# A change to a kernel

A Trainium2 kernel in raw Bass. Each change is traced through the code before it is run; then its result is given, and at the end why.

## The inputs

From the reference program:

~~~python
kernel_name = 'mk_conv_preact_d1_conv_nchw384_r2_6287c4'
_drawn_inputs = setup_inputs
def setup_inputs(seed: int=0):
    np.random.seed(seed)
    _w = jnp.asarray
    def _rec_inputs():
        import jax
        import jax.numpy as jnp
        _gk = jax.random.key(seed)
        x = -0.0001538 + 1 * jax.random.normal(jax.random.fold_in(_gk, 1), (16, 192, 32, 32), jnp.float32)
        return x
    x = _rec_inputs()
    def _L0_conv_setup():
        import jax, jax.numpy as jnp
        import numpy as np
        DIM = 192
        DIM_HEAD = 32
        NUM_HEAD = DIM // DIM_HEAD
        SCALE = DIM_HEAD ** (-0.5)
        key = jax.random.key(seed)
        k1, k2, k3, k4 = jax.random.split(key, 4)
        x = jax.random.normal(k1, (16, DIM, 32, 32), dtype=jnp.float32)
        qkv_w = jax.random.normal(k2, (3 * DIM, DIM), dtype=jnp.float32) * DIM ** (-0.5)
        proj_w = jax.random.normal(k3, (DIM, DIM), dtype=jnp.float32) * DIM ** (-0.5)
        proj_b = jax.random.normal(k4, (DIM,), dtype=jnp.float32) * 0.01
        return {'x': x, 'qkv_w': qkv_w, 'proj_w': proj_w, 'proj_b': proj_b}
    _L0_conv_all = _L0_conv_setup()
    _L0_conv_in = {k: v for k, v in _L0_conv_all.items() if k in ('qkv_w', 'proj_w', 'proj_b')}
    del _L0_conv_all
    return {'x': x, 'L0_conv_qkv_w': _L0_conv_in['qkv_w'], 'L0_conv_proj_w': _L0_conv_in['proj_w'], 'L0_conv_proj_b': _L0_conv_in['proj_b']}
def setup_inputs(seed=0):
    import zlib
    import numpy as np
    out = dict(_drawn_inputs(seed))
    spreads = {}
    factors = {'L0_conv_proj_b': 6.007}
    for name, (base, spread) in spreads.items():
        noise = np.random.default_rng([zlib.crc32(name.encode()), seed]).standard_normal(out[name].shape)
        drawn = base * np.exp(spread * noise) if base else spread * noise
        out[name] = jnp.asarray(drawn.astype(out[name].dtype))
    for name, factor in factors.items():
        out[name] = (out[name] * factor).astype(out[name].dtype)
    return out
~~~

## The kernel

This version passes the check below.

~~~python
from contextlib import ExitStack
from math import sqrt
import numpy as np
import concourse.bass as bass
from concourse import mybir
F32 = mybir.dt.float32
F16 = mybir.dt.float16
ALU = mybir.AluOpType
ACT = mybir.ActivationFunctionType
AX_X = mybir.AxisListType.X
BATCH = 16
C = 192
H = W = 32
N = H * W
HEADS = 6
D = C // HEADS
GROUPS = 32
GROUP = C // GROUPS
EPS = 1e-5
SCALE = D ** -0.5
P = 128
HALF = 512
HALVES = N // HALF
TILES = N // P
PAIRS = HEADS // 2
SLOTS = PAIRS * TILES
CB = C - P
SCORE_UNITS = 4
SCORE_BANKS = 2
MAX_BANKS = 3
MAX_UNITS = SCORE_UNITS * SLOTS // MAX_BANKS
RING = 4
PAIR_RING = 4
OM = C // 2
STACK = 3 * D
SHIFTED = STACK + 2
SHIFT = 2.0 ** 15
LIMIT = 8192.0
XHAT_MAX = sqrt(GROUP * N)
PROJ_LIMIT = 64.0
LEAD = 12
SHIFT_SLOTS = {5: 1, 13: 2, 21: 0}
STATS_AT = ((16, 1), (16, 3), (17, 1), (17, 3))
AGGREGATE_AT = (20, 2)
MEAN_SLOT, VAR_SLOT = 0, 2
XHAT_AT = ((3, 3), (4, 1), (5, 3), (6, 1), (6, 3), (7, 3), (9, 1), (9, 3))
XLO_SLOTS = (8, 10)
QK_FIRST_SLOTS = (12, 13, 14, 15, 16, 17)
QK_SECOND_SLOTS = (17, 19, 22)
V_SECOND_SLOTS = (14, 15, 18, 20)
V_SLOTS = (7, 8, 11, 14)
QK_SLOTS = (12, 16, 19)
QK_LATE_SLOTS = (3, 4, 6)
PROJ_SLOTS = (17, 18, 20, 22)
EXTRA_SLOTS = (*SHIFT_SLOTS, MEAN_SLOT, VAR_SLOT, *V_SLOTS, *QK_SLOTS, *QK_LATE_SLOTS, *PROJ_SLOTS)
assert len(set(EXTRA_SLOTS)) == len(EXTRA_SLOTS)
STACK_SLOTS = {7: 0, 9: 1, 11: 2}
LOAD_SLOT = 10
PAIR = 2
PAIR_COUNTED = PAIR + 3
PAIRS_A_HEAD = TILES // PAIR
HEADS_TAKEN = TILES
SUMS_TAKEN = TILES + 4
SUMS_SPREAD = TILES + 5
INVERTED = TILES + 6
INV_SPREAD = TILES + 7
DIVIDED = TILES + 11
MOVED = (23, 22, 22)
COUNT_UNIT, HEADS_UNIT, SUMS_UNIT = 3, 2, 3
STATS = 9
XHAT = 8
LO = 2
MOVE = 16
ATTN_MOVES = 4
STACK_MOVES = 6
class Step:
    def __init__(self, b, at, extras):
        self.b = b
        self.parity = at % 2
        self.attend = 0 <= at < BATCH
        self.follow = 0 <= at + 1 < BATCH
        self.project_in = 0 <= at + 2 < BATCH
        self.take_stats = 0 <= at + 3 < BATCH
        self.tail = 0 <= at - 1 < BATCH
        self.qk_slots = {-2: QK_FIRST_SLOTS, -1: QK_SECOND_SLOTS}.get(at, QK_SLOTS)
        self.v_slots = V_SECOND_SLOTS if at == -1 else V_SLOTS
        self.late = at >= 0 and self.follow
        self.extras = extras
    def extra(self, s):
        if s in SHIFT_SLOTS and (self.follow if SHIFT_SLOTS[s] == 0 else self.attend):
            return "shift", SHIFT_SLOTS[s]
        if self.project_in and s in (MEAN_SLOT, VAR_SLOT):
            return ("mean", 0) if s == MEAN_SLOT else ("var", 0)
        if self.follow and s in self.v_slots:
            return "v", self.v_slots.index(s)
        if self.project_in and s in self.qk_slots:
            return "qk", self.qk_slots.index(s)
        if self.late and s in QK_LATE_SLOTS:
            return "qk", len(QK_SLOTS) + QK_LATE_SLOTS.index(s)
        if self.tail and s in PROJ_SLOTS:
            return "proj", PROJ_SLOTS.index(s)
        return None
    def maxed(self, s):
        if s < SLOTS - LEAD:
            return (self.b, self.parity, s + LEAD) if self.attend else None
        return (self.b + 1, 1 - self.parity, s + LEAD - SLOTS) if self.follow else None
    def shifted(self, pair):
        return (self.b + 1, 1 - self.parity) if pair == 0 else (self.b, self.parity)
    def made(self, i):
        return (self.b + 2, self.parity) if i < len(self.qk_slots) else (self.b + 1, 1 - self.parity)
    def ordinal(self, slot):
        return self.extras + sum(self.extra(s) is not None for s in range(slot))
    def due(self, s, offset, every):
        at = s - offset
        if at % every == 0 and at >= 0 and self.attend:
            return [(self.b, self.parity, at // every)]
        if at % every == 0 and -SLOTS <= at < 0 and self.tail:
            return [(self.b - 1, 1 - self.parity, (at + SLOTS) // every)]
        return []
    def moved(self, s):
        return [x for p in range(PAIRS) for x in self.due(s, MOVED[p], TILES) if x[2] == p]
SPREAD = 4 * HALF // P
SETUP = 19
LOOP_FIRST, LOOP_END = 1, 13
def run_steps(eng, step):
    extras = 0
    for at in range(-3, LOOP_FIRST):
        st = Step(at, at, extras)
        step(st)
        extras = st.ordinal(SLOTS)
    per = Step(LOOP_FIRST, LOOP_FIRST, 0).ordinal(SLOTS)
    with eng.Fori(0, (LOOP_END - LOOP_FIRST) // 2) as i:
        for k in range(2):
            step(Step(2 * i + (LOOP_FIRST + k), LOOP_FIRST + k, 2 * per * i + (extras + per * k)))
    extras += per * (LOOP_END - LOOP_FIRST)
    for at in range(LOOP_END, BATCH + 1):
        st = Step(at, at, extras)
        step(st)
        extras = st.ordinal(SLOTS)
def due(count):
    return not isinstance(count, int) or count > 0
def group_norm_attention(nc, x, qkv_wT, proj_wT, proj_b, group_mean, identity, out):
    with ExitStack() as ctx:
        def sb(name, shape, dt):
            return ctx.enter_context(nc.sbuf_tensor(name, shape, dt))
        def psum(name, shape):
            return ctx.enter_context(nc.psum_tensor(name, shape, F32))
        def sem(name):
            return ctx.enter_context(nc.semaphore(name))
        scores_ps = psum("scores_ps", [P, SCORE_BANKS, HALF])
        max_ps = psum("max_ps", [P, MAX_BANKS, HALF])
        extra_ps = psum("extra_ps", [P, HALF])
        heads_ps = psum("heads_ps", [P, HALF])
        sums_ps = psum("sums_ps", [P, HALF])
        q_stack = sb("q_stack", [P, 2, HEADS, N], F16)
        k_stack = sb("k_stack", [P, 2, HEADS, N], F16)
        v_sb = sb("v_sb", [P, 2, TILES, C], F32)
        probs = sb("probs", [P, 2, RING, N], F32)
        prob_pairs = sb("prob_pairs", [P, 2, PAIR_RING, N], F32)
        xhat_a_hi = sb("xhat_a_hi", [P, 2, N], F16)
        xhat_a_lo = sb("xhat_a_lo", [P, 2, N], F16)
        xhat_b = sb("xhat_b", [P, 2, N], F16)
        xhat = sb("xhat", [P, 2, N], F32)
        x_sb = sb("x_sb", [P, 2, N], F32)
        qk_hi = sb("qk_hi", [P, 3, N], F16)
        qk_lo = sb("qk_lo", [P, 3, N], F16)
        heads_sb = sb("heads_sb", [P, 2, HALF], F32)
        sums_sb = sb("sums_sb", [P, HALF], F32)
        sums_spread = sb("sums_spread", [P, SPREAD], F32)
        inv_spread = sb("inv_spread", [P, SPREAD], F32)
        inv_rows = nc.dram_tensor("inv_rows", (4, HALF), F32, kind="Internal").ap()
        inv_sb = sb("inv_sb", [P, HALF], F32)
        heads_out = sb("heads_out", [P, HALF], F32)
        heads_hi = sb("heads_hi", [P, HALF], F16)
        heads_lo = sb("heads_lo", [P, HALF], F16)
        attn_a_hi = sb("attn_a_hi", [P, N], F16)
        attn_a_lo = sb("attn_a_lo", [P, N], F16)
        attn_b = sb("attn_b", [P, N], F16)
        x_res = sb("x_res", [OM, 2, N], F32)
        projected = sb("projected", [OM, 2, HALF], F32)
        w_f32 = prob_pairs[:, 0, 0:2, 0:3 * C]
        wp_f32 = prob_pairs[:, 0, 2:4, 0:C]
        w_abs = prob_pairs[:, 1, 0:2, 0:3 * C]
        wp_abs = prob_pairs[:, 1, 2:4, 0:C]
        w_hi = sb("w_hi", [P, 2, 3 * C], F16)
        w_lo = sb("w_lo", [P, 2, 3 * C], F16)
        wp_hi = sb("wp_hi", [P, 2, C], F16)
        wp_lo = sb("wp_lo", [P, 2, C], F16)
        bias = sb("bias", [OM, 2], F32)
        mean_a = sb("mean_a", [P, 2, P], F32)
        mean_b = sb("mean_b", [CB, 2, P], F32)
        ident = sb("ident", [P, P], F32)
        ones = sb("ones", [P, P], F32)
        l1_max = sb("l1_max", [P, 4], F32)
        unscale = sb("unscale", [P, 4], F32)
        rescale = sb("rescale", [P, 4], F32)
        proj_unscale = sb("proj_unscale", [P, 1], F32)
        exp_scale = sb("exp_scale", [P, 1], F32)
        half_stats = sb("half_stats", [P, 2, HALVES, 6], F32)
        chan_stats = sb("chan_stats", [P, 2, 2], F32)
        neg_mu = sb("neg_mu", [P, 2], F32)
        mu_off = sb("mu_off", [P, 2], F32)
        mu_off2 = sb("mu_off2", [P, 2], F32)
        chan_var = sb("chan_var", [P, 2], F32)
        var_eps = sb("var_eps", [P, 2], F32)
        minus_half = sb("minus_half", [P, 2], F32)
        rstd = sb("rstd", [P, 2], F32)
        neg_mu_rstd = sb("neg_mu_rstd", [P, 2], F32)
        half_max = sb("half_max", [P, 2, TILES, HALVES], F32)
        neg_max = sb("neg_max", [P, 2 * TILES], F32)
        shift_rows = sb("shift_rows", [2 * TILES, 2, P], F16)
        const_loaded = sem("const_loaded")
        setup = sem("setup")
        l1_ready = sem("l1_ready")
        shift_set = sem("shift_set")
        x_loaded = sem("x_loaded")
        stats_step = sem("stats_step")
        halves_seen = sem("halves_seen")
        rstd_step = sem("rstd_step")
        xhat_ready = sem("xhat_ready")
        xlo_ready = sem("xlo_ready")
        max_filled = [sem(f"max_filled{i}") for i in range(MAX_BANKS)]
        max_read = [sem(f"max_read{i}") for i in range(MAX_BANKS)]
        extra_filled = sem("extra_filled")
        extra_freed = sem("extra_freed")
        qk_hi_ready = sem("qk_hi_ready")
        stacked = [sem(f"stacked{p}") for p in range(PAIRS)]
        neg_max_ready = sem("neg_max_ready")
        shift_step = sem("shift_step")
        shift_moved = sem("shift_moved")
        scores_ready = sem("scores_ready")
        probs_ready = sem("probs_ready")
        pairs_added = sem("pairs_added")
        heads_done = sem("heads_done")
        sums_done = sem("sums_done")
        heads_taken = sem("heads_taken")
        sums_taken = sem("sums_taken")
        sums_spread_out = sem("sums_spread_out")
        inverted = sem("inverted")
        inv_gathered = sem("inv_gathered")
        inv_broadcast = sem("inv_broadcast")
        divided = sem("divided")
        heads_hi_ready = sem("heads_hi_ready")
        heads_lo_ready = sem("heads_lo_ready")
        proj_taken = sem("proj_taken")
        residual_added = sem("residual_added")
        attn_moved = sem("attn_moved")
        res_loaded = sem("res_loaded")
        y_stored = sem("y_stored")
        block = ctx.enter_context(nc.Block())
        @block.sync
        def _(sp):
            sp.dma_start(w_f32[:, 0, :], qkv_wT[0:P, :]).then_inc(const_loaded, MOVE)
            for r in range(2):
                sp.dma_start(w_f32[CB * r:CB * (r + 1), 1, :], qkv_wT[P:C, :]).then_inc(const_loaded, MOVE)
            sp.dma_start(wp_f32[:, 0, :], proj_wT[0:P, :]).then_inc(const_loaded, MOVE)
            for r in range(2):
                sp.dma_start(wp_f32[CB * r:CB * (r + 1), 1, :], proj_wT[P:C, :]).then_inc(const_loaded, MOVE)
            sp.dma_start(bias[:, :], proj_b).then_inc(const_loaded, MOVE)
            sp.dma_start(ident[:, :], identity).then_inc(const_loaded, MOVE)
            sp.dma_start(mean_a[:, 0, :], group_mean[0:P, 0:P]).then_inc(const_loaded, MOVE)
            sp.dma_start(mean_b[:, 0, :], group_mean[P:C, 0:P]).then_inc(const_loaded, MOVE)
            for r in range(2):
                to = slice(CB * r, CB * (r + 1))
                sp.dma_start(mean_a[:, 1, to], group_mean[0:P, P:C]).then_inc(const_loaded, MOVE)
                sp.dma_start(mean_b[:, 1, to], group_mean[P:C, P:C]).then_inc(const_loaded, MOVE)
            def load_x(j):
                sp.dma_start(x_sb[:, 0, :], x[j, 0:P, :]).then_inc(x_loaded, MOVE)
                for r in range(2):
                    sp.dma_start(x_sb[CB * r:CB * (r + 1), 1, :], x[j, P:C, :]).then_inc(x_loaded, MOVE)
            load_x(0)
            sp.sem_inc(y_stored, MOVE)
            def stack_pair(par, p):
                for stack, row, parts in ((q_stack, 2 * D * p, (qk_hi, qk_lo, qk_hi)),
                                          (k_stack, C + 2 * D * p, (qk_hi, qk_hi, qk_lo))):
                    for n, part in enumerate(parts):
                        sp.dma_start(stack[D * n:D * (n + 1), par, 2 * p:2 * p + 2, :],
                                     part[row % P:row % P + 2 * D, row // P, :]).then_inc(stacked[p], MOVE)
            def step(st):
                b = st.b
                for s in range(SLOTS):
                    if s == QK_FIRST_SLOTS[-1] + 1 and not st.follow and st.project_in:
                        sp.wait_ge(extra_freed, st.ordinal(s))
                        for p in range(PAIRS):
                            stack_pair(st.parity, p)
                    if s in STACK_SLOTS and st.late:
                        sp.wait_ge(extra_freed, st.ordinal(QK_LATE_SLOTS[-1]) + 1)
                        stack_pair(1 - st.parity, STACK_SLOTS[s])
                    if s > 0 and st.extra(s - 1) is not None and st.extra(s - 1)[0] == "shift":
                        p = st.extra(s - 1)[1]
                        j, par = st.shifted(p)
                        sp.wait_ge(shift_step, 2 * (PAIRS * j + p + 1))
                        for part in range(2):
                            sp.dma_start(q_stack[STACK + part:STACK + part + 1, par, 2 * p:2 * p + 2, :],
                                         shift_rows[:, part, :]).then_inc(shift_moved, MOVE)
                    for j, par, p in st.due(s, SUMS_SPREAD, TILES):
                        k = PAIRS * j + p
                        sp.wait_ge(sums_taken, k + 1)
                        sp.dma_start(sums_spread[:, :], sums_sb[0:P:D, :]
                                     ).then_inc(sums_spread_out, MOVE)
                    for j, par, p in st.due(s, INV_SPREAD, TILES):
                        k = PAIRS * j + p
                        sp.wait_ge(inverted, k + 1)
                        sp.dma_start(inv_rows[:, :].rearrange("g (q n) -> (g q) n", n=SPREAD),
                                     inv_spread[:, :]).then_inc(inv_gathered, MOVE)
                        sp.wait_ge(inv_gathered, MOVE * (k + 1))
                        sp.dma_start(inv_sb[:, :], inv_rows[:, :].unsqueeze(1).broadcast_to([4, D, HALF])
                                     ).then_inc(inv_broadcast, MOVE)
                    for j, par, p in st.moved(s):
                        if p == 0 and st.tail:
                            sp.wait_ge(residual_added, 4 * b)
                        else:
                            sp.wait_ge(heads_lo_ready, PAIRS * j + p + 1)
                        for half in range(HALVES):
                            n, rows = slice(HALF * half, HALF * (half + 1)), slice(2 * D * half, 2 * D * (half + 1))
                            for lo, (to, row) in enumerate((((attn_a_hi, 0), (attn_a_lo, 0)),
                                                            ((attn_a_hi, 2 * D), (attn_a_lo, 2 * D)),
                                                            ((attn_b, 0), (attn_b, 2 * D)))[p]):
                                sp.dma_start(to[row:row + 2 * D, n],
                                             (heads_hi, heads_lo)[lo][rows, :]).then_inc(attn_moved, MOVE)
                    if s == 4 and st.tail:
                        sp.wait_ge(y_stored, MOVE * b)
                        sp.dma_start(x_res[:, :, :],
                                     x[b - 1, :, :].rearrange("(t p) n -> p t n", p=OM)).then_inc(res_loaded, MOVE)
                    if s == LOAD_SLOT and st.project_in and not (isinstance(b, int) and b + 3 >= BATCH):
                        sp.wait_ge(xhat_ready, XHAT * (b + 3))
                        load_x(b + 3)
                    if s == SLOTS - 1 and st.tail:
                        sp.wait_ge(residual_added, 4 * b)
                        sp.dma_start(out[b - 1, :, :].rearrange("(t p) n -> p t n", p=OM),
                                     x_res[:, :, :]).then_inc(y_stored, MOVE)
            run_steps(sp, step)
            sp.wait_ge(y_stored, MOVE * (BATCH + 1))
        @block.tensor
        def _(pe):
            pe.wait_ge(setup, 5)
            for i in range(4):
                ps = extra_ps[:, 0:C] if i == 3 else (scores_ps[:, i, 0:C] if i < 2 else max_ps[:, 0, 0:C])
                w = (wp_abs[:, :, :] if i == 3 else w_abs[:, :, C * i:C * (i + 1)])
                pe.matmul(ps, ones[:, :], w[:, 0, :], start=True, stop=False)
                last = pe.matmul(ps, ones[0:CB, :], w[0:CB, 1, :], start=False, stop=True)
            last.then_inc(l1_ready, 1)
            def row_max(st, s, u):
                j, par, s = st.maxed(s)
                p, tile = divmod(s, TILES)
                a, half = divmod(u, 2)
                h = 2 * p + a
                turn, bank = divmod(SCORE_UNITS * s + u, MAX_BANKS)
                g = MAX_UNITS * j + turn
                if tile == 0 and u == 0:
                    pe.wait_ge(stacked[p], MOVE * STACK_MOVES * (j + 1))
                if due(g):
                    pe.wait_ge(max_read[bank], g)
                pe.matmul(max_ps[:, bank, :], q_stack[0:STACK, par, h, P * tile:P * (tile + 1)],
                          k_stack[0:STACK, par, h, HALF * half:HALF * (half + 1)],
                          start=True, stop=True).then_inc(max_filled[bank], 1)
            def fill(st, s, part):
                kind, i = st.extra(s)
                g = st.ordinal(s)
                if part == 0 and due(g):
                    pe.wait_ge(extra_freed, g)
                last = None
                if kind == "shift" and part == 0:
                    pe.wait_ge(neg_max_ready, PAIRS * st.shifted(i)[0] + i + 1)
                    last = pe.transpose(extra_ps[0:2 * TILES, 0:P], neg_max[:, :], ident[:, :])
                elif kind in ("mean", "var") and part == 0:
                    pe.wait_ge(stats_step, STATS * (st.b + 2) + (6 if kind == "mean" else 9))
                    for t in range(2):
                        per_chan = (chan_stats[:, 0, 0:1], chan_stats[0:CB, 1, 0:1]) if kind == "mean" else \
                            (chan_var[:, 0:1], chan_var[0:CB, 1:2])
                        pe.matmul(extra_ps[:, t:t + 1], mean_a[:, t, :], per_chan[0], start=True, stop=False)
                        last = pe.matmul(extra_ps[:, t:t + 1], mean_b[:, t, :], per_chan[1],
                                         start=False, stop=True)
                elif kind == "qk":
                    t, half = divmod(i, 2)
                    j, par = st.made(i)
                    if i == 0 and part == 0:
                        pe.wait_ge(xlo_ready, LO * (j + 1))
                    o, n = slice(P * t, P * (t + 1)), slice(HALF * half, HALF * (half + 1))
                    last = product(part, extra_ps[:, :], w_hi[:, :, o], w_lo[:, :, o], xhat_a_hi[:, par, n],
                                   xhat_a_lo[:, par, n], xhat_b[:, par, n])
                elif kind == "v":
                    par, o = 1 - st.parity, slice(2 * C, 3 * C)
                    n = slice(P * (2 * i + part), P * (2 * i + part + 1))
                    to = extra_ps[:, C * part:C * (part + 1)]
                    pe.matmul(to, xhat_a_hi[:, par, n], w_hi[:, 0, o], start=True, stop=False)
                    pe.matmul(to, xhat_a_hi[:, par, n], w_lo[:, 0, o], start=False, stop=False)
                    pe.matmul(to, xhat_a_lo[:, par, n], w_hi[:, 0, o], start=False, stop=False)
                    pe.matmul(to, xhat_b[:, par, n], w_hi[:, 1, o], start=False, stop=False)
                    second = pe.matmul(to, xhat_b[0:CB, par, n], w_lo[0:CB, 1, o], start=False, stop=True)
                    last = second if part == 1 else None
                elif kind == "proj":
                    t, half = divmod(i, 2)
                    if i == 0 and part == 0:
                        pe.wait_ge(attn_moved, MOVE * ATTN_MOVES * PAIRS * st.b)
                    o, n = slice(OM * t, OM * (t + 1)), slice(HALF * half, HALF * (half + 1))
                    last = product(part, extra_ps[0:OM, :], wp_hi[:, :, o], wp_lo[:, :, o], attn_a_hi[:, n],
                                   attn_a_lo[:, n], attn_b[:, n])
                if last is not None:
                    last.then_inc(extra_filled, 1)
            def product(part, to, hi, lo, a_hi, a_lo, b):
                if part == 0:
                    pe.matmul(to, hi[:, 0, :], a_hi, start=True, stop=False)
                    pe.matmul(to, lo[:, 0, :], a_hi, start=False, stop=False)
                    pe.matmul(to, hi[:, 0, :], a_lo, start=False, stop=False)
                    return None
                pe.matmul(to, hi[:, 1, :], b, start=False, stop=False)
                return pe.matmul(to, lo[0:CB, 1, :], b[0:CB, :], start=False, stop=True)
            def score(st, s, u):
                p, tile = divmod(s, TILES)
                a, half = divmod(u, 2)
                h, g = 2 * p + a, SCORE_UNITS * (SLOTS * st.b + s) + u
                if tile == 0 and u == 0:
                    pe.wait_ge(shift_moved, MOVE * 2 * (PAIRS * st.b + p + 1))
                if due(g - SCORE_BANKS + 1):
                    pe.wait_ge(probs_ready, g - SCORE_BANKS + 1)
                pe.matmul(scores_ps[:, u_bank(s, u), :],
                          k_stack[0:SHIFTED, st.parity, h, P * tile:P * (tile + 1)],
                          q_stack[0:SHIFTED, st.parity, h, HALF * half:HALF * (half + 1)],
                          start=True, stop=True).then_inc(scores_ready, 1)
            def weigh(b, par, s):
                p, tile = divmod(s, TILES)
                pe.wait_ge(probs_ready, SCORE_UNITS * (SLOTS * b + s + 1))
                if tile == 0 and due(PAIRS * b + p):
                    pe.wait_ge(heads_taken, PAIRS * b + p)
                for half in range(HALVES):
                    for a in range(2):
                        at, h = D * (2 * half + a), 2 * p + a
                        last = pe.matmul(heads_ps[at:at + D, :],
                                         v_sb[:, par, tile, D * h:D * (h + 1)],
                                         probs[:, a, s % RING, HALF * half:HALF * (half + 1)],
                                         start=(tile == 0), stop=(tile == TILES - 1))
                last.then_inc(heads_done, 1)
            def count(b, q):
                p, at_pair = divmod(q, PAIRS_A_HEAD)
                pe.wait_ge(pairs_added, 2 * (SLOTS // PAIR * b + q + 1))
                if at_pair == 0 and due(PAIRS * b + p):
                    pe.wait_ge(sums_taken, PAIRS * b + p)
                for half in range(HALVES):
                    for a in range(2):
                        at = D * (2 * half + a)
                        last = pe.matmul(sums_ps[at:at + D, :], ones[:, 0:D],
                                         prob_pairs[:, a, q % PAIR_RING, HALF * half:HALF * (half + 1)],
                                         start=(at_pair == 0), stop=(at_pair == PAIRS_A_HEAD - 1))
                last.then_inc(sums_done, 1)
            pe.wait_ge(setup, SETUP)
            pe.wait_ge(shift_set, 1)
            def step(st):
                for s in range(SLOTS):
                    for u in range(SCORE_UNITS):
                        if st.attend:
                            score(st, s, u)
                        if u == 1:
                            if s == 0 and st.tail:
                                weigh(st.b - 1, 1 - st.parity, SLOTS - 1)
                            elif s > 0 and st.attend:
                                weigh(st.b, st.parity, s - 1)
                        if u >= 2 and st.extra(s) is not None:
                            fill(st, s, u - 2)
                        if u == COUNT_UNIT:
                            for j, par, q in st.due(s, PAIR_COUNTED, PAIR):
                                count(j, q)
                        if st.maxed(s) is not None:
                            row_max(st, s, u)
            run_steps(pe, step)
        @block.scalar
        def _(act):
            def take(st, s):
                kind, i = s > 0 and st.extra(s - 1) or (None, 0)
                if kind in ("qk", "v", "proj"):
                    g = st.ordinal(s - 1)
                    act.wait_ge(extra_filled, g + 1)
                if kind == "qk":
                    t, half = divmod(i, 2)
                    if i == 0 and due(st.b + 2):
                        for p in range(PAIRS):
                            act.wait_ge(stacked[p], MOVE * STACK_MOVES * (st.b + 2))
                    nc.scalar.copy(qk_hi[:, t, HALF * half:HALF * (half + 1)],
                                   extra_ps[:, :]).then_inc(qk_hi_ready, 1)
                elif kind == "v":
                    nc.scalar.copy(v_sb[:, 1 - st.parity, 2 * i:2 * i + 2, :].rearrange("p t c -> p (t c)"),
                                   extra_ps[:, 0:2 * C]).then_inc(extra_freed, 1)
                elif kind == "proj":
                    if i >= 2:
                        act.wait_ge(residual_added, 4 * (st.b - 1) + i - 1)
                    elif i == 0:
                        act.wait_ge(res_loaded, MOVE * st.b)
                    nc.scalar.activation(projected[:, i % 2, :], extra_ps[0:OM, :], ACT.Identity,
                                         bias=bias[:, i // 2:i // 2 + 1], scale=proj_unscale[0:OM, 0:1]
                                         ).then_inc(extra_freed, 1)
            def split_heads(st, s):
                for j, par, p in st.due(s, DIVIDED + 1, TILES):
                    k = PAIRS * j + p
                    act.wait_ge(divided, k + 1)
                    if due(k):
                        act.wait_ge(attn_moved, MOVE * ATTN_MOVES * k)
                    nc.scalar.copy(heads_hi[:, :], heads_out[:, :]).then_inc(heads_hi_ready, 1)
            def normalise(st, k):
                t, hi, half = k // 4, k // 2 % 2, k % 2
                if k == 0:
                    act.wait_ge(rstd_step, 2 * (st.b + 3))
                    if due(st.b + 2):
                        act.wait_ge(xlo_ready, LO * (st.b + 2))
                n = slice(HALF * half, HALF * (half + 1))
                to = (xhat[:, t, n], (xhat_a_hi, xhat_b)[t][:, st.parity, n])[hi]
                nc.scalar.activation(to, x_sb[:, t, n], ACT.Identity, bias=neg_mu_rstd[:, t:t + 1],
                                     scale=rstd[:, t:t + 1]).then_inc(xhat_ready, 1)
            def copy_heads(st, s):
                for j, par, p in st.due(s, HEADS_TAKEN, TILES):
                    k = PAIRS * j + p
                    act.wait_ge(heads_done, TILES * (k + 1))
                    if due(k - 1):
                        act.wait_ge(divided, k - 1)
                    nc.scalar.copy(heads_sb[:, (par + p) % 2, :], heads_ps[:, :]).then_inc(heads_taken, 1)
            def copy_sums(st, s):
                for j, par, p in st.due(s, SUMS_TAKEN, TILES):
                    k = PAIRS * j + p
                    act.wait_ge(sums_done, PAIRS_A_HEAD * (k + 1))
                    if due(k):
                        act.wait_ge(sums_spread_out, MOVE * k)
                    nc.scalar.copy(sums_sb[:, :], sums_ps[:, :]).then_inc(sums_taken, 1)
            def between(st, s, u):
                if u == 1:
                    split_heads(st, s)
                if st.project_in and (s, u) in XHAT_AT:
                    normalise(st, XHAT_AT.index((s, u)))
                if u == HEADS_UNIT:
                    copy_heads(st, s)
                if u == SUMS_UNIT:
                    copy_sums(st, s)
            def step(st):
                for s in range(SLOTS):
                    take(st, s)
                    if st.attend:
                        for u in range(SCORE_UNITS):
                            a, half = divmod(u, 2)
                            g = SCORE_UNITS * (SLOTS * st.b + s) + u
                            if u == 0 and due(SLOTS * st.b + s - RING + 1):
                                act.wait_ge(heads_done, SLOTS * st.b + s - RING + 1)
                                act.wait_ge(pairs_added, 2 * (SLOTS // 2 * st.b + (s - RING) // 2 + 1))
                            act.wait_ge(scores_ready, g + 1)
                            nc.scalar.activation(probs[:, a, s % RING, HALF * half:HALF * (half + 1)],
                                                 scores_ps[:, u_bank(s, u), :], ACT.Exp,
                                                 scale=exp_scale[:, 0:1]).then_inc(probs_ready, 1)
                            between(st, s, u)
                    else:
                        for u in range(SCORE_UNITS):
                            between(st, s, u)
            run_steps(act, step)
        @block.gpsimd
        def _(pool):
            nc.gpsimd.memset(k_stack[STACK:SHIFTED, :, :, :], SHIFT).then_inc(shift_set, 1)
            def step(st):
                for s in range(SLOTS):
                    if st.project_in and s == VAR_SLOT:
                        pool.wait_ge(extra_freed, st.ordinal(s) + 1)
                        nc.gpsimd.tensor_tensor(rstd[:, :], var_eps[:, :], minus_half[:, :],
                                                ALU.pow).then_inc(rstd_step, 1)
                        pool.wait_ge(rstd_step, 2 * (st.b + 2) + 1)
                        nc.gpsimd.tensor_tensor(neg_mu_rstd[:, :], neg_mu[:, :], rstd[:, :],
                                                ALU.mult).then_inc(rstd_step, 1)
                    if st.project_in and s == XLO_SLOTS[0]:
                        pool.wait_ge(xhat_ready, XHAT * (st.b + 2) + XHAT // 2)
                        nc.gpsimd.tensor_tensor(xhat_a_lo[:, st.parity, :], xhat[:, 0, :],
                                                xhat_a_hi[:, st.parity, :], ALU.subtract).then_inc(xlo_ready, 1)
                    if st.project_in and s == XLO_SLOTS[1]:
                        pool.wait_ge(xhat_ready, XHAT * (st.b + 3))
                        if st.attend:
                            pool.wait_ge(pairs_added, 2 * (SLOTS // 2 * st.b + s // 2))
                        else:
                            pool.wait_ge(xlo_ready, 2 * (st.b + 2) + 1)
                        nc.gpsimd.tensor_tensor(xhat_b[CB:P, st.parity, :], xhat[CB:P, 1, :],
                                                xhat_b[CB:P, st.parity, :], ALU.subtract).then_inc(xlo_ready, 1)
                        pool.wait_ge(xlo_ready, 2 * (st.b + 3))
                    for j, par, p in st.due(s, DIVIDED, TILES):
                        k = PAIRS * j + p
                        pool.wait_ge(inv_broadcast, MOVE * (k + 1))
                        if due(k):
                            pool.wait_ge(heads_lo_ready, k)
                        nc.gpsimd.tensor_tensor(heads_out[:, :], heads_sb[:, (par + p) % 2, :], inv_sb[:, :],
                                                ALU.mult).then_inc(divided, 1)
                    for j, par, p in st.due(s, DIVIDED + 2, TILES):
                        k = PAIRS * j + p
                        pool.wait_ge(heads_hi_ready, k + 1)
                        nc.gpsimd.tensor_tensor(heads_lo[:, :], heads_out[:, :], heads_hi[:, :],
                                                ALU.subtract).then_inc(heads_lo_ready, 1)
                    if st.tail and s - 1 in PROJ_SLOTS:
                        i = PROJ_SLOTS.index(s - 1)
                        t, half = divmod(i, 2)
                        pool.wait_ge(extra_freed, st.ordinal(s - 1) + 1)
                        if i == 0:
                            pool.wait_ge(res_loaded, MOVE * st.b)
                        n = slice(HALF * half, HALF * (half + 1))
                        nc.gpsimd.tensor_tensor(x_res[:, t, n], projected[:, i % 2, :], x_res[:, t, n],
                                                ALU.add).then_inc(residual_added, 1)
                    if st.attend and s % 2 == 1:
                        j = s // 2
                        for a in range(2):
                            pool.wait_ge(probs_ready, SCORE_UNITS * (SLOTS * st.b + s) + 2 * (a + 1))
                            counted = SLOTS // PAIR * st.b + j - PAIR_RING + 1
                            if a == 0 and due(counted):
                                pool.wait_ge(sums_done, counted)
                            nc.gpsimd.tensor_tensor(prob_pairs[:, a, j % PAIR_RING, :],
                                                    probs[:, a, (s - 1) % RING, :],
                                                    probs[:, a, s % RING, :], ALU.add).then_inc(pairs_added, 1)
            run_steps(pool, step)
        @block.vector
        def _(dve):
            nc.vector.memset(minus_half[:, :], -0.5)
            nc.vector.memset(ones[:, :], 1.0).then_inc(setup, 1)
            dve.wait_ge(const_loaded, MOVE * 14)
            for t in range(2):
                for w, absolute in ((w_f32, w_abs), (wp_f32, wp_abs)):
                    nc.vector.scalar_tensor_tensor(out=absolute[:, t, :], in0=w[:, t, :], scalar=-1.0,
                                                   in1=w[:, t, :], op0=ALU.mult,
                                                   op1=ALU.max).then_inc(setup, 1)
            dve.wait_ge(l1_ready, 1)
            nc.vector.tensor_reduce(l1_max[:, 0:2], scores_ps[:, 0:2, 0:C], AX_X, ALU.max).then_inc(setup, 1)
            nc.vector.tensor_reduce(l1_max[:, 2:3], max_ps[:, 0, 0:C], AX_X, ALU.max).then_inc(setup, 1)
            nc.vector.tensor_reduce(l1_max[:, 3:4], extra_ps[:, 0:C], AX_X, ALU.max).then_inc(setup, 1)
            dve.wait_ge(setup, 8)
            nc.vector.tensor_scalar(unscale[:, 0:3], l1_max[:, 0:3], XHAT_MAX / LIMIT, 1e-30,
                                    ALU.mult, ALU.max).then_inc(setup, 1)
            nc.vector.tensor_scalar(unscale[:, 3:4], l1_max[:, 3:4], 1.0 / PROJ_LIMIT, 1e-30,
                                    ALU.mult, ALU.max).then_inc(setup, 1)
            dve.wait_ge(setup, 10)
            nc.vector.reciprocal(rescale[:, :], unscale[:, :]).then_inc(setup, 1)
            nc.vector.tensor_scalar(exp_scale[:, :], unscale[:, 0:1], unscale[:, 1:2], SCALE,
                                    ALU.mult, ALU.mult)
            nc.vector.tensor_scalar(proj_unscale[:, :], unscale[:, 2:3], unscale[:, 3:4], None, ALU.mult)
            dve.wait_ge(setup, 11)
            for i in range(3):
                sec = slice(C * i, C * (i + 1))
                nc.vector.tensor_scalar(w_f32[:, :, sec], w_f32[:, :, sec], rescale[:, i:i + 1], None,
                                        ALU.mult).then_inc(setup, 1)
            nc.vector.tensor_scalar(wp_f32[:, :, :], wp_f32[:, :, :], rescale[:, 3:4], None,
                                    ALU.mult).then_inc(setup, 1)
            dve.wait_ge(setup, 15)
            nc.vector.tensor_copy(w_hi[:, :, :], w_f32[:, :, :]).then_inc(setup, 1)
            nc.vector.tensor_copy(wp_hi[:, :, :], wp_f32[:, :, :]).then_inc(setup, 1)
            dve.wait_ge(setup, 17)
            nc.vector.tensor_tensor(w_lo[:, :, :], w_f32[:, :, :], w_hi[:, :, :], ALU.subtract).then_inc(setup, 1)
            nc.vector.tensor_tensor(wp_lo[:, :, :], wp_f32[:, :, :], wp_hi[:, :, :],
                                    ALU.subtract).then_inc(setup, 1)
            def half_statistics(st, n):
                t, half = divmod(n, 2)
                if n == 0:
                    dve.wait_ge(x_loaded, MOVE * 3 * (st.b + 4))
                nc.vector.bn_stats(half_stats[:, t, half, :],
                                   x_sb[:, t, HALF * half:HALF * (half + 1)]).then_inc(stats_step, 1)
            def statistics(st):
                dve.wait_ge(stats_step, STATS * (st.b + 3) + 4)
                dve.sem_inc(halves_seen, 1)
                for t in range(2):
                    nc.vector.bn_aggr(chan_stats[:, t, :],
                                      half_stats[:, t, :, :].rearrange("p a b -> p (a b)")).then_inc(stats_step, 1)
            def row_max(st, s, u):
                j, par, s = st.maxed(s)
                p, tile = divmod(s, TILES)
                a, half = divmod(u, 2)
                k = PAIRS * j + p
                turn, bank = divmod(SCORE_UNITS * s + u, MAX_BANKS)
                dve.wait_ge(max_filled[bank], MAX_UNITS * j + turn + 1)
                if tile == 0 and u == 0 and due(k):
                    dve.wait_ge(neg_max_ready, k)
                nc.vector.tensor_reduce(half_max[:, a, tile, half:half + 1], max_ps[:, bank, :], AX_X,
                                        ALU.max).then_inc(max_read[bank], 1)
            def read(st, s):
                kind, i = st.extra(s)
                g = st.ordinal(s)
                if kind == "shift":
                    k = PAIRS * st.shifted(i)[0] + i
                    dve.wait_ge(extra_filled, g + 1)
                    if due(k):
                        dve.wait_ge(shift_moved, MOVE * 2 * k)
                    turned = extra_ps[0:2 * TILES, 0:P]
                    nc.vector.tensor_scalar(shift_rows[:, 0, :], turned, 1.0 / SHIFT, None,
                                            ALU.mult).then_inc(shift_step, 1)
                    dve.wait_ge(shift_step, 2 * k + 1)
                    nc.vector.scalar_tensor_tensor(out=shift_rows[:, 1, :], in0=turned, scalar=1.0 / SHIFT,
                                                   in1=shift_rows[:, 0, :], op0=ALU.mult,
                                                   op1=ALU.subtract).then_inc(shift_step, 1)
                    dve.wait_ge(shift_step, 2 * k + 2)
                    dve.sem_inc(extra_freed, 1)
                elif kind == "mean":
                    j = st.b + 2
                    dve.wait_ge(extra_filled, g + 1)
                    nc.vector.tensor_tensor(mu_off[:, :], chan_stats[:, :, 0], extra_ps[:, 0:2],
                                            ALU.subtract).then_inc(stats_step, 1)
                    nc.vector.tensor_scalar(neg_mu[:, :], extra_ps[:, 0:2], -1.0, None,
                                            ALU.mult).then_inc(extra_freed, 1)
                    dve.wait_ge(stats_step, STATS * j + 7)
                    nc.vector.tensor_tensor(mu_off2[:, :], mu_off[:, :], mu_off[:, :],
                                            ALU.mult).then_inc(stats_step, 1)
                    dve.wait_ge(stats_step, STATS * j + 8)
                    nc.vector.tensor_tensor(chan_var[:, :], chan_stats[:, :, 1], mu_off2[:, :],
                                            ALU.add).then_inc(stats_step, 1)
                elif kind == "var":
                    dve.wait_ge(extra_filled, g + 1)
                    nc.vector.tensor_scalar(var_eps[:, :], extra_ps[:, 0:2], EPS, None,
                                            ALU.add).then_inc(extra_freed, 1)
                elif kind == "qk":
                    t, half = divmod(i, 2)
                    n = slice(HALF * half, HALF * (half + 1))
                    dve.wait_ge(qk_hi_ready, 6 * st.made(i)[0] + i + 1)
                    nc.vector.tensor_tensor(qk_lo[:, t, n], extra_ps[:, :], qk_hi[:, t, n],
                                            ALU.subtract).then_inc(extra_freed, 1)
            def step(st):
                for s in range(SLOTS):
                    for u in range(SCORE_UNITS):
                        if u == 0 and s > 0 and st.extra(s - 1) is not None:
                            read(st, s - 1)
                        if st.take_stats and (s, u) in STATS_AT:
                            half_statistics(st, STATS_AT.index((s, u)))
                        if st.take_stats and (s, u) == AGGREGATE_AT:
                            statistics(st)
                        if st.maxed(s) is not None:
                            row_max(st, s, u)
                    for j, par, p in st.due(s, INVERTED, TILES):
                        k = PAIRS * j + p
                        dve.wait_ge(sums_spread_out, MOVE * (k + 1))
                        if due(k):
                            dve.wait_ge(inv_gathered, MOVE * k)
                        nc.vector.reciprocal(inv_spread[:, :], sums_spread[:, :]).then_inc(inverted, 1)
                    if st.maxed(s) is not None and st.maxed(s)[2] % TILES == TILES - 1:
                        j, par, at = st.maxed(s)
                        for bank in range(MAX_BANKS):
                            dve.wait_ge(max_read[bank], MAX_UNITS * j
                                        + (SCORE_UNITS * (at + 1) - bank + MAX_BANKS - 1) // MAX_BANKS)
                        nc.vector.tensor_reduce(neg_max[:, :],
                                                half_max[:, :, :, :].rearrange("p a t h -> p (a t) h"),
                                                AX_X, ALU.max, negate=True).then_inc(neg_max_ready, 1)
            run_steps(dve, step)
def u_bank(s, u):
    return (SCORE_UNITS * s + u) % SCORE_BANKS
def kernel(x, L0_conv_qkv_w, L0_conv_proj_w, L0_conv_proj_b):
    import concourse.bacc as bacc
    from concourse.bass_utils import run_bass_kernel_spmd
    channel = np.arange(C) // GROUP
    paired = np.arange(C).reshape(PAIRS, 2, D).transpose(0, 2, 1).reshape(C)
    order = np.concatenate([paired, C + paired, np.arange(2 * C, 3 * C)])
    arrays = {
        "x": np.ascontiguousarray(x).reshape(BATCH, C, N),
        "qkv_wT": np.ascontiguousarray(np.asarray(L0_conv_qkv_w).T[:, order]),
        "proj_wT": np.ascontiguousarray(np.asarray(L0_conv_proj_w).T),
        "proj_b": np.ascontiguousarray(np.asarray(L0_conv_proj_b).reshape(2, OM).T),
        "group_mean": np.where(channel[:, None] == channel[None, :], np.float32(1.0 / GROUP), np.float32(0.0)),
        "identity": np.eye(P, dtype=np.float32),
    }
    nc = bacc.Bacc("TRN2", target_bir_lowering=False, num_devices=1)
    ins = [nc.dram_tensor(name, a.shape, mybir.dt.from_np(a.dtype), kind="ExternalInput").ap()
           for name, a in arrays.items()]
    out = nc.dram_tensor("out", (BATCH, C, N), F32, kind="ExternalOutput").ap()
    group_norm_attention(nc, *ins, out)
    r = run_bass_kernel_spmd(nc, [arrays], core_ids=[0])
    return r.results[0]["out"].reshape(BATCH, C, H, W)
~~~

## The check

Each version is built for the chip and then run in the instruction-level simulator with its race detector on. The run must end, and the outputs must be finite and agree with the reference within bounds. A version can fail by a data race, a semaphore race, a deadlock, NaN or inf, wrong values, a read of memory that it has not written, or a refusal by the build. The simulator fills memory that was never written with NaN and refuses most reads of bytes that still belong to an earlier tile.

## Change 1, to the kernel above

~~~diff
--- before.py
+++ after.py
@@ -59,6 +59,7 @@
 PAIR = 2
 PAIR_COUNTED = PAIR + 3
 PAIRS_A_HEAD = TILES // PAIR
+BIAS_SLOT = 9
 HEADS_TAKEN = TILES
 SUMS_TAKEN = TILES + 4
 SUMS_SPREAD = TILES + 5
@@ -177,7 +178,6 @@
         attn_a_lo = sb("attn_a_lo", [P, N], F16)
         attn_b = sb("attn_b", [P, N], F16)
         x_res = sb("x_res", [OM, 2, N], F32)
-        projected = sb("projected", [OM, 2, HALF], F32)
         w_f32 = prob_pairs[:, 0, 0:2, 0:3 * C]
         wp_f32 = prob_pairs[:, 0, 2:4, 0:C]
         w_abs = prob_pairs[:, 1, 0:2, 0:3 * C]
@@ -242,8 +242,8 @@
         divided = sem("divided")
         heads_hi_ready = sem("heads_hi_ready")
         heads_lo_ready = sem("heads_lo_ready")
-        proj_taken = sem("proj_taken")
-        residual_added = sem("residual_added")
+        res_seen = sem("res_seen")
+        res_biased = sem("res_biased")
         attn_moved = sem("attn_moved")
         res_loaded = sem("res_loaded")
         y_stored = sem("y_stored")
@@ -308,7 +308,7 @@
                                      ).then_inc(inv_broadcast, MOVE)
                     for j, par, p in st.moved(s):
                         if p == 0 and st.tail:
-                            sp.wait_ge(residual_added, 4 * b)
+                            sp.wait_ge(extra_freed, st.ordinal(PROJ_SLOTS[-1]) + 1)
                         else:
                             sp.wait_ge(heads_lo_ready, PAIRS * j + p + 1)
                         for half in range(HALVES):
@@ -326,7 +326,7 @@
                         sp.wait_ge(xhat_ready, XHAT * (b + 3))
                         load_x(b + 3)
                     if s == SLOTS - 1 and st.tail:
-                        sp.wait_ge(residual_added, 4 * b)
+                        sp.wait_ge(extra_freed, st.ordinal(PROJ_SLOTS[-1]) + 1)
                         sp.dma_start(out[b - 1, :, :].rearrange("(t p) n -> p t n", p=OM),
                                      x_res[:, :, :]).then_inc(y_stored, MOVE)
             run_steps(sp, step)
@@ -387,7 +387,7 @@
                     pe.matmul(to, xhat_a_hi[:, par, n], w_lo[:, 0, o], start=False, stop=False)
                     pe.matmul(to, xhat_a_lo[:, par, n], w_hi[:, 0, o], start=False, stop=False)
                     pe.matmul(to, xhat_b[:, par, n], w_hi[:, 1, o], start=False, stop=False)
-                    second = pe.matmul(to, xhat_b[0:CB, par, n], w_lo[0:CB, 1, o], start=False, stop=True)
+                    second = pe.matmul(to, xhat_b[:, par, n], w_lo[:, 1, o], start=False, stop=True)
                     last = second if part == 1 else None
                 elif kind == "proj":
                     t, half = divmod(i, 2)
@@ -405,7 +405,7 @@
                     pe.matmul(to, hi[:, 0, :], a_lo, start=False, stop=False)
                     return None
                 pe.matmul(to, hi[:, 1, :], b, start=False, stop=False)
-                return pe.matmul(to, lo[0:CB, 1, :], b[0:CB, :], start=False, stop=True)
+                return pe.matmul(to, lo[:, 1, :], b, start=False, stop=True)
             def score(st, s, u):
                 p, tile = divmod(s, TILES)
                 a, half = divmod(u, 2)
@@ -467,7 +467,7 @@
         def _(act):
             def take(st, s):
                 kind, i = s > 0 and st.extra(s - 1) or (None, 0)
-                if kind in ("qk", "v", "proj"):
+                if kind in ("qk", "v"):
                     g = st.ordinal(s - 1)
                     act.wait_ge(extra_filled, g + 1)
                 if kind == "qk":
@@ -480,14 +480,6 @@
                 elif kind == "v":
                     nc.scalar.copy(v_sb[:, 1 - st.parity, 2 * i:2 * i + 2, :].rearrange("p t c -> p (t c)"),
                                    extra_ps[:, 0:2 * C]).then_inc(extra_freed, 1)
-                elif kind == "proj":
-                    if i >= 2:
-                        act.wait_ge(residual_added, 4 * (st.b - 1) + i - 1)
-                    elif i == 0:
-                        act.wait_ge(res_loaded, MOVE * st.b)
-                    nc.scalar.activation(projected[:, i % 2, :], extra_ps[0:OM, :], ACT.Identity,
-                                         bias=bias[:, i // 2:i // 2 + 1], scale=proj_unscale[0:OM, 0:1]
-                                         ).then_inc(extra_freed, 1)
             def split_heads(st, s):
                 for j, par, p in st.due(s, DIVIDED + 1, TILES):
                     k = PAIRS * j + p
@@ -584,15 +576,12 @@
                         pool.wait_ge(heads_hi_ready, k + 1)
                         nc.gpsimd.tensor_tensor(heads_lo[:, :], heads_out[:, :], heads_hi[:, :],
                                                 ALU.subtract).then_inc(heads_lo_ready, 1)
-                    if st.tail and s - 1 in PROJ_SLOTS:
-                        i = PROJ_SLOTS.index(s - 1)
-                        t, half = divmod(i, 2)
-                        pool.wait_ge(extra_freed, st.ordinal(s - 1) + 1)
-                        if i == 0:
-                            pool.wait_ge(res_loaded, MOVE * st.b)
-                        n = slice(HALF * half, HALF * (half + 1))
-                        nc.gpsimd.tensor_tensor(x_res[:, t, n], projected[:, i % 2, :], x_res[:, t, n],
-                                                ALU.add).then_inc(residual_added, 1)
+                    if st.tail and s == BIAS_SLOT:
+                        pool.wait_ge(res_loaded, MOVE * st.b)
+                        pool.sem_inc(res_seen, 1)
+                        for t in range(2):
+                            nc.gpsimd.tensor_scalar(x_res[:, t, :], x_res[:, t, :], bias[:, t:t + 1], None,
+                                                    ALU.add).then_inc(res_biased, 1)
                     if st.attend and s % 2 == 1:
                         j = s // 2
                         for a in range(2):
@@ -699,6 +688,15 @@
                     dve.wait_ge(extra_filled, g + 1)
                     nc.vector.tensor_scalar(var_eps[:, :], extra_ps[:, 0:2], EPS, None,
                                             ALU.add).then_inc(extra_freed, 1)
+                elif kind == "proj":
+                    t, half = divmod(i, 2)
+                    n = slice(HALF * half, HALF * (half + 1))
+                    if i == 0:
+                        dve.wait_ge(res_biased, 2 * st.b)
+                    dve.wait_ge(extra_filled, g + 1)
+                    nc.vector.scalar_tensor_tensor(out=x_res[:, t, n], in0=extra_ps[0:OM, :],
+                                                   scalar=proj_unscale[0:OM, 0:1], in1=x_res[:, t, n],
+                                                   op0=ALU.mult, op1=ALU.add).then_inc(extra_freed, 1)
                 elif kind == "qk":
                     t, half = divmod(i, 2)
                     n = slice(HALF * half, HALF * (half + 1))
~~~

### Trace

1. The diff in order.
 - Adds `BIAS_SLOT = 9`.
 - Drops SBUF `projected` (4 KiB a partition).
 - Replaces semaphores `proj_taken`, `residual_added` by `res_seen`, `res_biased`.
 - SP, `st.moved` with p == 0 and tail: the wait becomes `extra_freed >= st.ordinal(PROJ_SLOTS[-1]) + 1`; guards DMAs reading `heads_hi`, `heads_lo` and writing `attn_a_hi`, `attn_a_lo`.
 - SP, output store at s = 23: same replacement; reads `x_res`.
 - PE, `v` and `product`: the last matmul contracts 128 rows, not `0:CB`.
 - ACT: the `proj` evacuation goes, with waits on `extra_filled`, `residual_added`, `res_loaded`.
 - Pool: the residual add and its `extra_freed` wait go; at s = 9 a bias add on `x_res`, two `res_biased` increments, one `res_seen`.
 - DVE: new `proj` branch, `extra_ps` times `proj_unscale` plus `x_res`, incrementing `extra_freed`.

2. Matmul rows. `w_lo[:, 1, o]` rows 64..127: the weights are loaded at `CB * r` for r = 0, 1, and `w_lo[:, :, :]` is written for all 128 partitions, so the rows exist. `xhat_b[CB:P]` holds the low residue after Pool's subtract, and PE waits `xlo_ready, LO * (j + 1)`. The neighbouring matmul `hi[:, 1, :]` with `b` already reads all 128 rows. `attn_b` gets rows 0..63 and 64..127 from the high and low parts. The added product is low times low, which belongs in the exact product. The accumulation flags are unchanged. Closed.

3. Bias add. For b = 1 SP loads `x_res` at s = 4 after `y_stored >= 16`, which its own first `sem_inc` meets; Pool at s = 9 waits `res_loaded >= 16` and adds `bias[:, t:t + 1]`, shapes [96, 1024] and [96, 1]. At b = 2 the numbers are 32 and 32; at b = 16, 256. Is `bias` loaded for Pool? DVE waits all 14 constant DMAs (1+2+1+2+1+1+2+4 = 14), and Pool waited on DVE's `extra_freed` at the var slot of earlier steps. Both operands are in SBUF, which GpSimd may access. `sem_inc(res_seen, 1)` has no waiter, as with `halves_seen`.

4. DVE branch. Before i = 0 it waits `res_biased, 2 * st.b`: 2 at b = 1, 32 at b = 16, equal to two increments for each tail step. Operands are [96, 512], with one tensor input in PSUM, output in SBUF, and all start at partition 0; this fits the Trainium skill's PSUM page, which permits one PSUM tensor input for VectorE. `proj_unscale` is DVE's own earlier write; the later wait `setup, 15` covers instructions after it on that FIFO engine, so it has finished. This branch writes each (t, half) piece of `x_res` once per step.

5. Does `extra_freed` keep its chain? PE waits `extra_freed, g` before each fill, and exactly one engine increments per extra: DVE now for proj, after `extra_filled, g + 1`. One increment per ordinal remains, and ACT no longer touches that turn. The store at s = 23 waits for ordinal(22) + 1, which DVE produces at its s = 23, u = 0, after all four `x_res` writes. The store closes. Cycle? Pool at s = 9 of step b needs SP's s = 4, which needs the preceding store, which needs the preceding step's proj; nothing there needs Pool's later slots. No deadlock found.

6. SP's moved wait. `MOVED[0] = 23`, so pair p = 0 of step b moves at s = 23. With tail true (b = 1..15) SP runs the `extra_freed` wait alone, skipping `heads_lo_ready`. The DMAs then read `heads_hi` and `heads_lo` for k = 3b. Who writes these? ACT writes `heads_hi` at s = 20 (`DIVIDED + 1`); Pool writes `heads_lo` at s = 21 (`DIVIDED + 2`). Formerly `residual_added >= 4 * b` came from Pool at s = 23, after Pool's s = 21 instruction, so it carried the order. Does the new value carry it?

7. Trace back from `extra_freed` of proj 3. DVE at s = 23 waits `extra_filled`, raised by PE at s = 22, u = 3. PE's latest score there waits `probs_ready` for g - 1, an ACT Exp at s = 22. ACT passed split_heads at s = 20, so `heads_hi` is ordered. For Pool, ACT at s = 22 waits `pairs_added >= 2 * (12b + (22 - 4) // 2 + 1) = 2 * (12b + 10)`, meaning pair adds j = 0..9 of the step; j = 9 is Pool's s = 19 work. `heads_lo` comes at s = 21, before add j = 10, which needs 2 * (12b + 11). That is not waited for until ACT's s = 24.

8. Other paths to Pool's s = 21? PE's count at s = 21 is q = 8, needing `pairs_added` 2 * (12b + 9). Its weigh waits only `probs_ready`. DVE's own Pool wait is `res_biased`, Pool's s = 9. SP's own waits before s = 23: `sums_taken`, `inverted`, `shift_step`, `attn` loads, `xhat_ready`; none comes from that Pool slot. `heads_lo_ready` is awaited by Pool's later divide and by SP for p = 1, 2 only, the latter at s = 6 and s = 14 of the next step. No path exists.

9. Concrete trip, b = 1, k = 3: Pool's subtract into `heads_lo` waits `heads_hi_ready >= 4` and raises `heads_lo_ready` to 4. SP's copies of `heads_lo` rows 0..63 and 64..127 into `attn_a_lo` wait only for `extra_freed`. The read and write are unordered. The architecture overview in the Trainium skill says engines run in parallel and synchronize only through semaphores, so issue position gives nothing. The same occurs at b = 2 through 15.

10. Weighing. Bias, residual, matmul rows and the store are ordered and legal. The `heads_lo` read lost the order its former Pool semaphore implied; stale values could follow on some schedules, but the missing edge is there on every one, so the race detector is expected to report a data race on `heads_lo` first.

Verdict before the run: it fails with a data race (chance of passing: 5 in 100).

### Result

The version failed with a data race.

~~~text
RaceCondition: Single-core race (core 0)
READ(heads_lo) without proper synchronization with prior op WRITE(heads_lo) which is Pool instruction #77, but this READ is only synchronized with Pool instructions through #76. The current op is SDMA packets on HWDGE queue of SP (qSPDynamicHW) engines 0,1,2,3,4,5,6,7,8,9,10,11,12,13,14,15 (#126 on engine 0).
Prior Instruction I-8641 :  PL TensorTensor wait:S[heads_hi_ready]>=R[Pool_tmp_8618] out=[dt.float16@heads_lo_set:[[512, 128], [1, 512]]] in=[dt.float32@heads_out_set:[[512, 128], [1, 512]], dt.float16@heads_hi_set:[[512, 128], [1, 512]]] op=AluOpType.subtract  update:S[heads_lo_ready]++1
Current Instruction I-282 :  SP DMACopy out=[dt.float16@attn_a_lo_set:[[1024, 64], [1, 512]]] in=[dt.float16@heads_lo_set:[[512, 64], [1, 512]]] queue=qSPDynamicHW mode=Copy oob_is_err=True cce_op=AluOpType.bypass single_packet=False ant_dge_precooked=False  update:S[attn_moved]+=16
~~~

## Trying a fix

Steps 6 to 9 found this fault: Pool #77 is the `subtract` writing `heads_lo`, and SP's #126 on engine 0 copies it into `attn_a_lo` with only #76 ordered. SP must await `heads_lo_ready` for p = 0 too, and keep `extra_freed`, which protects `attn_a_hi` and `attn_a_lo`.

~~~diff
--- before.py
+++ after.py
@@ -310,6 +310,5 @@
                         if p == 0 and st.tail:
                             sp.wait_ge(extra_freed, st.ordinal(PROJ_SLOTS[-1]) + 1)
-                        else:
-                            sp.wait_ge(heads_lo_ready, PAIRS * j + p + 1)
+                        sp.wait_ge(heads_lo_ready, PAIRS * j + p + 1)
                         for half in range(HALVES):
                             n, rows = slice(HALF * half, HALF * (half + 1)), slice(2 * D * half, 2 * D * (half + 1))
~~~

For b = 1 the copies now wait `heads_lo_ready >= 4`, raised by Pool's s = 21 subtract, which itself follows `heads_hi_ready >= 4`; both sources are covered. `extra_freed` still orders the copies after the projection reads. Pool reaches s = 21 without any SP work of s = 23, so no cycle is added, and Pool raises the semaphore in order. A hidden fault in the new `x_res` hand-offs is the remaining, small risk. Chance of passing: 92 in 100.

The patched version passed the check.

The pass confirms that the added wait closes the reported race and that no other fault shows under this check; the patched version was not run on a chip. The patch cures the fault: SP waits on the writer's own semaphore. It keeps all of change 1 and gives up only the freedom to copy before the subtract. Neither the bias add nor the 128-row matmuls were tested alone.

## Why change 1 failed

The rule is in the Trainium skill's architecture overview: engines synchronize only through semaphores. Before change 1 SP waited `residual_added, 4 * b`. Pool raised the last of those increments at s = 23, after its own subtract at s = 21, so one wait covered both the projection reads and `heads_lo`. On a chip the unguarded copy could take stale or partial low parts; this was not run.

The trace in hindsight. The verdict was right. Steps 6 and 7 decided it: they found the skipped wait and counted that the DVE chain covers Pool's work no later than the add at s = 19, before the subtract at s = 21.

Step 8 is false in two phrases. The first says that `heads_lo_ready` is awaited "by SP for p = 1, 2 only". At b = 0 `st.tail` is false, so p = 0 takes the `else` and waits `heads_lo_ready` at 1. From b = 1 to 15 the phrase holds, so the finding stands. The second lists "`attn` loads" among SP's own waits: SP has no wait on `attn_moved`. The list also leaves out its waits on `extra_freed`, `inv_gathered` and `y_stored`, none of which depends on that step's Pool subtract at s = 21.

The pass of the patched version supports the closings on the bias add, the store and the 128-row matmuls under this check.

To carry over. When a wait on one engine's semaphore is replaced by a wait on another engine's, list every earlier read or write that the old wait also ordered and that the work after the wait conflicts with: those of the old engine by queue position, and those that the old engine had itself waited for. Then trace whether the new wait, or another one, still orders each of them.
